# A change to a kernel

A Trainium2 kernel in raw Bass. Each change is traced through the code before it is run; then its result is given, and at the end why.

## The inputs

From the reference program:

~~~python
kernel_name = 'mk_gnn_ffn_d2_gnn_r8_ac5d8b'
~~~

The reference program's inputs, by name, type and shape:

~~~text
x: float32 [1250, 1024]
src: int32 [41250]
dst: int32 [41250]
edge_weight: float32 [41250]
L0_gnn_bias: float32 [1024]
L0_ffn_wg: float32 [1024, 8]
L0_ffn_w1: float32 [8, 1024, 512]
L0_ffn_b1: float32 [8, 512]
L0_ffn_w2: float32 [8, 512, 1024]
L0_ffn_b2: float32 [8, 1024]
L1_gnn_W: float32 [1024, 1024]
L1_gnn_b: float32 [1024]
L1_ffn_w1: float32 [4096, 1024]
L1_ffn_w2: float32 [1024, 4096]
~~~

## The kernel

This version passes the check below. Parts that the changes do not touch are left out, as marked.

~~~python
from contextlib import ExitStack
import concourse.bass as bass
from concourse import mybir
F32 = mybir.dt.float32
F16 = mybir.dt.float16
F8 = mybir.dt.float8e4
I32 = mybir.dt.int32
I16 = mybir.dt.int16
U32 = mybir.dt.uint32
ALU = mybir.AluOpType
ACT = mybir.ActivationFunctionType
AX = mybir.AxisListType
P = 128
N = 1250
D = 1024
NT = (N + P - 1) // P
LAST = N - (NT - 1) * P
NP = NT * P
KD = D // P
# ... lines 20 to 36 left out
FH = 4096
KF = FH // P
# ... lines 39 to 45 left out
    def __init__(self, eng, sem, base=0):
        self.eng, self.sem, self.base, self.n = eng, sem, base, 0
# ... lines 48 to 54 left out
def build_kernel(nc, x_in, src_in, dst_in, ew_in, bias0_in, wg_in, w1_in, b1_in, w2_in, b2_in,
                 gw_in, gb_in, f1_in, f2_in, out):
    ctx = ExitStack()
    with ctx:
# ... lines 59 to 68 left out
        def sb(area, name, shape, dt):
            n = 1
            for d in shape[1:]:
                n *= d
            size = (n * (2 if dt == F16 else 1 if dt == F8 else 4) + 31) // 32 * 32
            off = cur[area]
            cur[area] = off + size
            assert cur[area] <= lim[area], (area, name, cur[area] - lim[area])
            return nc.alloc_sbuf_tensor_at(name, shape, dt, offset=off)
        def restart(area, off):
            cur[area] = off
        def sem(name):
            return ctx.enter_context(nc.semaphore(name))
        x = sb("x", "x", [P, NT, D], F32)
        id16 = sb("misc", "id16", [P, P], F16)
        id32 = sb("misc", "id32", [P, P], F32)
        tri = sb("misc", "tri", [P, P], F16)
        ones16 = sb("misc", "ones16", [P, P], F16)
        ones32 = sb("misc", "ones32", [P, P], F32)
        bias_b = sb("misc", "bias_b", [P, D], F32)
        stats = sb("misc", "stats", [P, 2, 6], F32)
        mv_one = sb("misc", "mv_one", [P, 2], F32)
        mv = sb("misc", "mv", [P, NT, 2], F32)
        rstd = sb("misc", "rstd", [P, NT], F32)
        rtmp = sb("misc", "rtmp", [P, 2], F32)
        consts = sb("misc", "consts", [P, 4], F32)
        rounds_i = sb("misc", "rounds_i", [1, 2], I32)
        abs_acc = sb("misc", "abs_acc", [P, 32], F32)
        sw = sb("misc", "sw", [P, 8], F32)
        gates = sb("misc", "gates", [P, 2, NT], F32)
        slot_i = sb("misc", "slot_i", [P, 2 * NT], I32)
        tok_i = sb("misc", "tok_i", [P, 3 * NE], I32)
        b1c = sb("misc", "b1c", [P, NE, KH], F32)
        dinv = sb("misc", "dinv", [P, 3, NT], F32)
        fs = sb("misc", "fs", [P, 2, 16], F32)
        hm = sb("misc", "hm", [P, 2, 8], F32)
        wg32 = sb("misc", "wg32", [P, KD, NE], F32)
        wgs = sb("misc", "wgs", [P, KD, 2 * NE], F16)
        misc_mark = cur["misc"]
        w_at = sb("misc", "w_at", [P, 2, 2], F32)
        w_mid = sb("misc", "w_mid", [P, 2], F32)
        w_neg = sb("misc", "w_neg", [P, 2], F32)
        offs = sb("misc", "offs", [P, 4], F32)
        cur0 = sb("misc", "cur0", [P, 2], F32)
        start_f = sb("misc", "start_f", [P, 2], F32)
        nom = sb("misc", "nom", [P, 2], F32)
        far = sb("misc", "far", [P, 2], F32)
        pos = sb("misc", "pos", [P, 2], F32)
        idx_i = sb("misc", "idx_i", [P, 2], I32)
        zero = sb("misc", "zero", [P, 1], F32)
        flag = sb("misc", "flag", [P, 8], F32)
        flag16 = sb("misc", "flag16", [P, 2], F16)
# ... lines 121 to 125 left out
        restart("ln", OFF_LN)
# ... lines 127 to 130 left out
        restart("ln", OFF_LN)
# ... lines 132 to 136 left out
        wt_h = sb("big", "wt_h", [P, KD, D], F16)
        wt_l = sb("big", "wt_l", [P, KD, D], F16)
        abs_in = sb("big", "abs_in", [P, 2, 2048], F32)
        g_dst = sb("big", "g_dst", [P, 2, CAPW], I32)
        g_src = sb("big", "g_src", [P, 2, CAPW], I32)
        g_w = sb("big", "g_w", [P, 2, CAPW], F32)
        s_hi = sb("big", "s_hi", [P, CAPW], I32)
        s_lo = sb("big", "s_lo", [P, CAPW], I32)
        k_q = sb("big", "k_q", [P, CAPW], F32)
        k_v = sb("big", "k_v", [P, CAPW], F32)
        k_t = sb("big", "k_t", [P, CAPW], F32)
        k_z = sb("big", "k_z", [P, CAPW], F32)
        iota_f = sb("big", "iota_f", [P, CAPW], F32)
        tab = sb("big", "tab", [P, 2, 4, 2 * P], F16)
        iota_j = sb("big", "iota_j", [P, P, SLOTS], F16)
        big_mark = cur["big"]
        o_src = sb("big", "o_src", [P, 2, 2 * WB // SLOTS, P, SLOTS], F16)
        o_key = sb("big", "o_key", [P, 2, 2 * WB // SLOTS, 156, SLOTS], F16)
        restart("big", big_mark)
        nat_i = sb("big", "nat_i", [P, 3, P + 1], I32)
        nat_h = sb("big", "nat_h", [P, 3, P + 2], F16)
        nat_e = sb("big", "nat_e", [P, 3, 2], F32)
        thr = sb("big", "thr", [P, NTH], F16)
        under = sb("big", "under", [P, 3, NTH], F16)
        edge = sb("big", "edge", [P, 3, NTH], F16)
        lt = sb("big", "lt", [P, 4, P], F32)
        inv = sb("big", "inv", [P, 3, P], F16)
        restart("big", OFF_BIG)
        wstage = sb("big", "wstage", [P, 4, 2048], F32)
        w1h = sb("big", "w1h", [P, KD, HID], F16)
        w1l = sb("big", "w1l", [P, KD, HID], F16)
        w2h = sb("big", "w2h", [P, KH, D], F16)
        w2l = sb("big", "w2l", [P, KH, D], F16)
        xdh = sb("big", "xdh", [P, KD, CAP], F16)
        xdl = sb("big", "xdl", [P, KD, CAP], F16)
        hth = sb("big", "hth", [P, KH, CAP], F16)
        htl = sb("big", "htl", [P, KH, CAP], F16)
        ht32 = sb("big", "ht32", [P, 2, CAP], F32)
# ... lines 175 to 180 left out
        restart("ln", OFF_LN)
        lmax = sb("ln", "lmax", [P, NT, 8], F32)
        lidx = sb("ln", "lidx", [P, NT, 8], U32)
        lidf = sb("ln", "lidf", [P, NT, 8], F32)
        mask = sb("ln", "mask", [P, 2, NT, NE], F16)
        tot_e = sb("ln", "tot_e", [P, NE, 2 * NT], F32)
        scan_o = sb("ln", "scan_o", [P, NE, 2 * NT], F32)
        loc3 = sb("ln", "loc3", [P, 2 * NT, NE], F32)
        rt = sb("ln", "rt", [P, 12, 2 * NT], F32)
        oh_lo = sb("ln", "oh_lo", [P, 2 * NT, P], F16)
        oh_hi = sb("ln", "oh_hi", [P, 2 * NT, 3 * NE], F16)
        oh_hi2 = sb("ln", "oh_hi2", [P, 2 * NT, 3 * NE], F16)
        restart("big", OFF_HS)
        xs_all = sb("big", "xs_all", [P, NT, 2 * D], F16)
        restart("big", OFF_BIG)
        gwt_h = sb("big", "gwt_h", [P, KD, D], F16)
        gwt_l = sb("big", "gwt_l", [P, KD, D], F16)
        h32 = sb("big", "h32", [P, D], F32)
        back_a = sb("big", "back_a", [P, 3, D], F32)
        restart("big", END - 4 * D)
        back_b = sb("big", "back_b", [P, D], F32)
        back = [back_a[:, 0, :], back_a[:, 1, :], back_a[:, 2, :], back_b[:, :]]
        restart("big", OFF_HS)
        hs_h = sb("big", "hs_h", [P, NT, D], F16)
        hs_l = sb("big", "hs_l", [P, NT, D], F16)
        restart("big", OFF_HS)
        gnat = sb("big", "gnat", [P, 2, D], F32)
        gnh = sb("big", "gnh", [P, 2, D], F16)
        gnl = sb("big", "gnl", [P, 2, D], F16)
        cur["wide"] = OFF_LN
        w1q = sb("wide", "w1q", [P, KD, FH], F8)
        w2q = sb("wide", "w2q", [P, KF, D], F8)
        stage_mark = cur["wide"]
        fnat_a = sb("wide", "fnat_a", [P, 3, D], F32)
        fnat = [fnat_a[:, 0, :], fnat_a[:, 1, :], fnat_a[:, 2, :], bias_b[:, :]]
        restart("misc", misc_mark)
        fq = sb("misc", "fq", [P, 2, D], F16)
        fneg = sb("misc", "fneg", [P, 2, D], F8)
        restart("wide", stage_mark)
        xn_f = sb("wide", "xn_f", [P, 2, D], F32)
        xq = sb("wide", "xq", [P, 2, D], F16)
        cur["late"] = OFF_AT
        hf = sb("late", "hf", [P, 2, FH], F32)
        restart("big", OFF_HS)
        hq = sb("big", "hq", [P, FH], F16)
        hqt = sb("big", "hqt", [P, KF, P], F16)
        out_t = sb("big", "out_t", [P, 2, D], F32)
        xqt = sb("big", "xqt", [P, 2, KD, P], F16)
        ps = ctx.enter_context(nc.psum_tensor("ps", [P, 8, 512], F32))
        def bank16(b):
# ... lines 231 to 236 stand in the diff
        s_x = sem("s_x")
        s_bias = sem("s_bias")
        s_b1 = sem("s_b1")
        s_wg = sem("s_wg")
        s_absin = [sem(f"s_absin{u}") for u in range(2)]
        s_const = sem("s_const")
        s_iota = sem("s_iota")
        s_dv = sem("s_dv")
        s_zero = sem("s_zero")
        s_nat = sem("s_nat")
        s_nil = sem("s_nil")
        s_edge = sem("s_edge")
        s_off = sem("s_off")
        s_flag = sem("s_flag")
        s_flagp = sem("s_flagp")
        s_rows = sem("s_rows")
        s_small = sem("s_small")
        s_idx = sem("s_idx")
        s_gat = [sem("s_gat0"), sem("s_gat1")]
        s_slo = sem("s_slo")
        s_pka = sem("s_pka")
        s_sq = sem("s_sq")
        s_pk = sem("s_pk")
        s_gen = sem("s_gen")
        s_batch = sem("s_batch")
        s_bev = sem("s_bev")
        s_piece = sem("s_piece")
        s_pa = sem("s_pa")
        s_pd = sem("s_pd")
        s_key = sem("s_key")
        s_kd = sem("s_kd")
        s_built = sem("s_built")
        s_absr = sem("s_absr")
# ... lines 270 to 290 left out
        s_toki = sem("s_toki")
        s_wst = [sem(f"s_wst{i}") for i in range(4)]
        s_wh = sem("s_wh")
        s_wl = sem("s_wl")
        s_g = [sem(f"s_gx{i}") for i in range(3)]
        s_gth, s_gtl = sem("s_gth"), sem("s_gtl")
        s_gch, s_gcl = sem("s_gch"), sem("s_gcl")
        s_g1 = sem("s_g1")
        s_g1r = sem("s_g1r")
        s_hh = sem("s_hh")
        s_hl = sem("s_hl")
        s_g2 = sem("s_g2")
        s_g2r = sem("s_g2r")
        s_b2 = sem("s_b2")
        s_eout = [sem("s_eout0"), sem("s_eout1")]
        s_back = [sem(f"s_back{i}") for i in range(4)]
        s_mix = sem("s_mix")
        s_gn = [sem("s_gn0"), sem("s_gn1")]
        s_gnh, s_gnl = sem("s_gnh"), sem("s_gnl")
        s_wtp = sem("s_wtp")
        s_wth, s_wtl = sem("s_wth"), sem("s_wtl")
        s_deg = sem("s_deg")
        s_degp = sem("s_degp")
        s_dinv = sem("s_dinv")
        s_dinv2 = sem("s_dinv2")
        s_hsh, s_hsl = sem("s_hsh"), sem("s_hsl")
        s_agg = sem("s_agg")
        s_aggread = sem("s_aggread")
        s_swp = sem("s_swp")
        s_swm = sem("s_swm")
        s_fn = [sem(f"s_fn{i}") for i in range(4)]
        s_fneg = sem("s_fneg")
        s_fq = sem("s_fq")
        s_ft = sem("s_ft")
# ... lines 325 to 337 stand in the diff
        s_held = sem("s_held")
        block = ctx.enter_context(nc.Block())
        R_GNN0, R_MOE, R_LIN1 = 0, NT, 2 * NT
        def parts(n, u):
            if isinstance(n, int) and R_MOE <= n < R_LIN1:
                return xs_all[:, n - R_MOE, 0:D], xs_all[:, n - R_MOE, D:2 * D]
            return xh[:, u, :], xl[:, u, :]
        def last_of(i, n, k=1):
            return isinstance(i, int) and i >= n - k
        def hold(eng):
            eng.sem_inc(s_held, 1)
        def pairs(eng, body, n=NT, peeled=2):
            if peeled < n:
                with eng.Fori(0, (n - peeled) // 2) as j:
                    for u in range(2):
                        body(2 * j + u, u)
            for i in range(n - peeled, n):
                body(i, i % 2)
        def ring(b):
            return slice(b * WB * WIN % RING, b * WB * WIN % RING + WB * WIN)
        def place(t, part):
            return 2 + 3 * t + part if t < KD else 2 + 3 * KD + 2 * (t - KD) + (part + 1) // 2
        PLACES = 2 + 3 * KD + 2 * (NT - KD)
        KSTEPS = 18
        def piece(pos):
            return slice(4 + 2 * (pos % 2), 6 + 2 * (pos % 2))
        @block.sync
        def _(sp):
            for u in range(2):
                sp.sem_inc(s_eout[u], 16)
                sp.sem_inc(s_out[u], 16)
            last_row = (ROWS - 1) * P
            for a in range(2):
# ... lines 371 to 388 left out
            with sp.Fori(0, sp.value_load(rounds_i[0:1, 0:1], min_val=1, max_val=FINAL)) as r:
# ... lines 390 to 393 left out
                hold(sp)
# ... lines 395 to 397 left out
            with sp.Fori(0, 8) as j:
# ... lines 399 to 414 left out
            sp.wait_ge(s_toki, 1)
            sp.wait_ge(s_xstore, 16 * NT)
            sp.dma_start(b2b[:, :], b2_in[0].partition_broadcast(P)).then_inc(s_b2, 16)
            expert_rows = eo_d.rearrange("(e s) d -> e s d", e=NE)
            def expert(e, ep):
                if not last_of(e, NE):
                    for q in range(4):
                        sp.wait_ge(s_wl, 4 * e + q + 1)
                        expert_piece(e + 1, q)
                for s in range(3):
                    u = (ep + s) % 2
                    sp.wait_ge(s_g2r, 3 + 6 * e + 2 * s + 2)
                    sp.dma_start(expert_rows[e][s * P:s * P + SM[s], :], eo[0:SM[s], u, :]).then_inc(s_eout[u], 16)
                if not last_of(e, NE):
                    sp.dma_start(b2b[:, :], b2_in[e + 1].partition_broadcast(P)).then_inc(s_b2, 16)
            pairs(sp, expert, NE)
            sp.dma_start(bias_b[:, :], gb_in.partition_broadcast(P)).then_inc(s_bias, 16)
            w1rows = gw_in.rearrange("(t p) d -> t p d", p=P)
            def w1_rows(i, u):
                sp.wait_ge(s_gnl, i + 1)
                sp.dma_start(gnat[:, u, :], w1rows[i]).then_inc(s_gn[u], 16)
            pairs(sp, w1_rows, KD)
            sp.wait_ge(s_mix, 2 * NT)
            sp.wait_ge(s_mmread, 2 + R_LIN1 + NT)
            f1v = f1_in.rearrange("(j u p) d -> j u p d", p=P, u=4)
            f2v = f2_in.rearrange("(j u p) (b d) -> b j u p d", p=P, u=4, b=4)
            with sp.Fori(0, KD) as j:
                for u in range(4):
                    sp.wait_ge(s_fq, 4 * j + u + 1)
                    sp.dma_start(fnat[u], f1v[j, u]).then_inc(s_fn[u], 16)
            for b in range(4):
                with sp.Fori(0, 2) as j:
                    for u in range(4):
# ... lines 448 to 460 stand in the diff
        @block.gpsimd
        def _(pool):
            g = nc.gpsimd
            ok = dict(allow_small_or_imprecise_dtypes=True)
            g.iota(thr[:, :], [[WIN, NTH]], base=0, channel_multiplier=0, **ok).then_inc(s_iota, 1)
            g.iota(nat_h[:, :, P + 1], [[P, 3]], base=0, channel_multiplier=1, **ok).then_inc(s_iota, 1)
            g.iota(w_at[:, :, :], [[WIN, 2], [WIN * P, 2]], base=0, channel_multiplier=WIN, **ok).then_inc(s_iota, 1)
            g.memset(zero[:, :], 0.0).then_inc(s_nil, 1)
            g.memset(at_h[:, :, :].rearrange("p t c -> p (t c)").bitcast(F32), 0.0).then_inc(s_zero, 1)
            g.iota(iota_f[:, :], [[1, CAPW]], base=0, channel_multiplier=0, **ok).then_inc(s_iota, 1)
            g.memset(ones16[:, :], 1.0).then_inc(s_iota, 1)
            g.iota(iota_j[:, :, :], [[1, P], [0, SLOTS]], base=0, channel_multiplier=0, **ok).then_inc(s_iota, 1)
            pool.wait_ge(s_iota, 6)
            g.affine_select(out=id16[:, :], in_=ones16[:, :], pattern=[[-1, P]], compare_op=ALU.is_equal,
                            fill=0.0, base=0, channel_multiplier=1).then_inc(s_iota, 1)
            def gather(n):
                pool.wait_ge(s_idx, n + 1)
                hold(pool)
                for k in range(2):
                    for tile, edge_in in ((g_dst, dst_in), (g_src, src_in), (g_w, ew_in)):
                        pool.indirect_dma_start(out=tile[:, k, :], out_offset=None, in_=edge_in.rearrange("(e o) -> e o", o=1),
                                                in_offset=bass.IndirectOffsetOnAxis(ap=idx_i[:, k:k + 1], axis=0)
                                                ).then_inc(s_gat[k], 16)
            gather(0)
            g.memset(x[:, NT - 1, :], 0.0).then_inc(s_const, 1)
            for k, v in enumerate((LN_EPS, -0.5, SX, 1.0)):
                g.memset(consts[:, k:k + 1], v).then_inc(s_const, 1)
            g.memset(ones32[:, :], 1.0).then_inc(s_const, 1)
            pool.wait_ge(s_const, 6)
            g.affine_select(out=id32[:, :], in_=ones32[:, :], pattern=[[-1, P]], compare_op=ALU.is_equal,
                            fill=0.0, base=0, channel_multiplier=1).then_inc(s_const, 1)
            g.affine_select(out=tri[:, :], in_=ones16[:, :], pattern=[[1, P]], compare_op=ALU.is_ge,
                            fill=0.0, base=0, channel_multiplier=-1).then_inc(s_const, 1)
# ... lines 494 to 504 left out
            with pool.Fori(0, more) as r:
                gather(r + 1)
            for k in range(2):
                pool.wait_ge(s_gat[k], 48 * more + 48)
                hold(pool)
# ... lines 510 to 558 left out
            with pool.Fori(0, NT) as i:
                rstd_tile(3 * NT + i, i, 3)
        @block.tensor
        def _(pe):
            mm, tr = nc.tensor.matmul, nc.tensor.transpose
# ... lines 564 to 570 left out
            for shift in range(2):
                for k in range(2):
                    for a in range(3):
                        last = mm(ps[:, shift, 130 * k:130 * k + 130], edge[:, a, P * k + shift:P * k + shift + P],
# ... lines 575 to 578 left out
            mm(ps[0:1, 7, 0:2], flag16[:, 0:1], ones16[:, 0:2], start=True, stop=True).then_inc(s_flagp, 1)
            def tables(r, k):
                pe.wait_ge(s_pk, 2 * r + k + 1)
                pe.wait_ge(s_pd, PLACES * r + k + 1)
                for a in range(4):
                    for c in range(2):
                        last = tr(bank16(piece(k).start)[:, a * CAPW + c * P:a * CAPW + (c + 1) * P],
                                  pk[:, k, a, c * P:(c + 1) * P], id16[:, :])
                last.then_inc(s_piece, 1)
            def batch(r, b):
# ... lines 589 to 592 left out
                for w in range(WB):
                    bank, col = 2 * u + w // 4, w % 4 * P
                    for c in range(2):
                        one_src = o_src[:, u, (2 * w + c) // SLOTS, :, (2 * w + c) % SLOTS]
                        one_key = o_key[:, u, (2 * w + c) // SLOTS, :, (2 * w + c) % SLOTS]
                        last = mm(ps[:, bank, col:col + keys], one_src, one_key[:, 0:keys], start=(w % 4 == 0 and c == 0),
                                  stop=(w % 4 == 3 and c == 1 and b >= W_BATCHES), skip_group_check=True)
                        if b < W_BATCHES:
                            last = mm(ps[:, bank, col + NT * WIN:col + keys], one_src, one_key[:, keys:156], start=False,
                                      stop=(w % 4 == 3 and c == 1), skip_group_check=True)
                last.then_inc(s_batch, 1)
            def counts(r, t, part):
# ... lines 605 to 610 left out
                flat = ps[:, banks, :].rearrange("p b c -> p (b c)")
                for old in (at_h, at_l):
                    for h in range(first * P, past * P, 512):
                        n = min(512, past * P - h)
                        mm(flat[:, h - first * P:h - first * P + n], id16[:, :], old[:, t, h:h + n],
                           start=(old is at_h), stop=False, skip_group_check=True)
                for k in range(first, past):
                    last = mm(flat[:, (k - first) * P:(k - first + 1) * P], st_c[:, k, dst], id16[:, :], start=False,
                              stop=(k % 4 == 3 or k == past - 1), skip_group_check=True)
                last.then_inc(s_piece, 1)
            def weights(r, t):
# ... lines 622 to 626 left out
                flat = ps[:, banks, :].rearrange("p b c -> p (b c)")
                for old in (wt_h, wt_l):
                    for h in range(0, D, 512):
                        mm(flat[:, h:h + 512], id16[:, :], old[:, t, h:h + 512], start=(old is wt_h), stop=False,
                           skip_group_check=True)
                for k in range(KD):
                    last = mm(flat[:, k * P:(k + 1) * P], st_w[:, k, dst], id32[:, :], start=False, stop=(k % 4 == 3),
# ... lines 634 to 637 left out
            with pe.Fori(0, pe.value_load(rounds_i[0:1, 0:1], min_val=1, max_val=FINAL)) as r:
# ... lines 639 to 656 left out
            def transposes(n, u):
# ... lines 658 to 661 left out
                for k in range(KD):
                    last = tr(bank16(4)[:, k * P:(k + 1) * P], hi[:, k * P:(k + 1) * P], id16[:, :])
# ... lines 664 to 667 left out
                for k in range(KD):
                    last = tr(bank16(5)[:, k * P:(k + 1) * P], lo[:, k * P:(k + 1) * P], id16[:, :])
                last.then_inc(s_tl, 1)
            def product(n, u, rh, rl):
# ... lines 672 to 674 left out
                for k in range(KD):
                    for a, (lhs, rhs) in enumerate(((xth, rh), (xth, rl), (xtl, rh))):
                        for h in range(2):
                            last = mm(ps[:, 2 * u + h, :], lhs[:, u, k, :], rhs[:, k, h * 512:(h + 1) * 512],
                                      start=(k == 0 and a == 0), stop=(k == KD - 1 and a == 2))
                last.then_inc(s_mm, 1)
            def normalised(r, body, peeled=2):
                transposes(r, 0)
                def step(i, u):
                    if not last_of(i, NT):
                        transposes(r + i + 1, 1 - u)
                    body(i, u)
                pairs(pe, step, peeled=peeled)
# ... lines 688 to 690 left out
            def logits_of(i, u):
# ... lines 692 to 695 left out
                for k in range(KD):
                    for a, lhs in enumerate((xth, xtl)):
                        last = mm(ps[:, 6 + u, 0:2 * NE], lhs[:, u, k, :], wgs[:, k, :],
# ... lines 699 to 703 left out
            mm(ps[:, 0, 0:2 * NT * NE], tri[:, :], masks, start=True, stop=True)
            mm(ps[:, 1, 0:2 * NT * NE], ones16[:, :], masks, start=True, stop=True).then_inc(s_cum, 1)
            pe.wait_ge(s_ohr, 1)
            for n in range(2 * NT):
                last = mm(ps[:, 2, 0:3 * NE], oh_lo[:, n, :], oh_hi2[:, n, :], start=(n == 0), stop=(n == 2 * NT - 1))
            last.then_inc(s_tok, 1)
            pe.wait_ge(s_toki, 1)
            def gathered(e, s):
                m, n = SM[s], 3 * e + s
                pe.wait_ge(s_g[s], 16 * e + 16)
                for part, (b, read, done) in enumerate(((4, s_gch, s_gth), (5, s_gcl, s_gtl))):
                    pe.wait_ge(read, n + 1)
                    hold(pe)
                    for k in range(KD):
                        c = part * D + k * P
                        last = tr(bank16(b)[:, k * P:k * P + m], gx[0:m, s, c:c + P], id16[0:m, 0:m])
                    last.then_inc(done, 1)
            def expert(e, ep):
# ... lines 722 to 724 left out
                for hb in range(KH):
                    pe.wait_ge(s_g1r, 4 * e + hb + 1)
                    for k in range(KD):
                        for a, (lhs, rhs) in enumerate(((w1h, xdh), (w1h, xdl), (w1l, xdh))):
                            last = mm(ps[:, 6 + hb % 2, 0:CAP], lhs[:, k, hb * P:(hb + 1) * P], rhs[:, k, :],
# ... lines 730 to 732 left out
                for s in range(3):
                    m = SM[s]
                    for h in range(2):
                        if not last_of(e, NE) and 2 * s + h < 3:
                            gathered(e + 1, 2 * s + h)
                        pe.wait_ge(s_g2r, 6 * e + 2 * s + h + 1)
                        for k in range(KH):
                            if s == 0 and h == 0:
                                pe.wait_ge(s_hl, 2 + 4 * e + k + 1)
                                hold(pe)
                            for a, (lhs, rhs) in enumerate(((hth, w2h), (hth, w2l), (htl, w2h))):
                                last = mm(ps[0:m, (2 * s + h) % 3, :], lhs[:, k, s * P:s * P + m],
# ... lines 745 to 749 left out
            pairs(pe, expert, NE)
            def w1_t(i, u):
                pe.wait_ge(s_gnh, i + 1)
                pe.wait_ge(s_wth, i + 1)
                for k in range(KD):
                    tr(bank16(4)[:, k * P:(k + 1) * P], gnh[:, u, k * P:(k + 1) * P], id16[:, :])
                pe.wait_ge(s_gnl, 2 + i + 1)
                pe.wait_ge(s_wtl, i + 1)
                for k in range(KD):
                    last = tr(bank16(5)[:, k * P:(k + 1) * P], gnl[:, u, k * P:(k + 1) * P], id16[:, :])
                last.then_inc(s_wtp, 1)
            pairs(pe, w1_t, KD)
            for i in range(NT):
                for b in range(NT):
                    for a, t in enumerate((at_h, at_l)):
                        last = mm(ps[:, 6, i:i + 1], t[:, b, i * P:(i + 1) * P], ones16[:, 0:1],
                                  start=(b == 0 and a == 0), stop=(b == NT - 1 and a == 1))
            last.then_inc(s_deg, 1)
            pe.wait_ge(s_swp, 1)
            mm(ps[:, 7, 0:2], ones32[:, :], sw[:, 0:2], start=True, stop=True).then_inc(s_swm, 1)
            pe.wait_ge(s_wth, 1 + KD)
            pe.wait_ge(s_wtl, 1 + KD)
            normalised(R_LIN1, lambda i, u: product(R_LIN1 + i, u, gwt_h, gwt_l))
            pe.wait_ge(s_hsh, NT)
            pe.wait_ge(s_hsl, 1 + NT)
            def weight_piece(n):
                pe.wait_ge(s_fq, 4 + n + 1)
                pe.wait_ge(s_fc, n + 1)
                for k in range(KD):
                    last = tr(bank16(4 + n % 4)[:, k * P:(k + 1) * P], fq[:, n % 2, k * P:(k + 1) * P], id16[:, :])
                last.then_inc(s_ft, 1)
            for i in range(NT):
                u = i % 2
                pe.wait_ge(s_aggread, i + 1)
                for a, rhs in enumerate((hs_h, hs_l)):
                    for h in range(2):
                        mm(ps[:, 2 * u + h, :], id16[:, :], rhs[:, i, h * 512:(h + 1) * 512], start=(a == 0), stop=False)
                for b in range(NT):
                    for a, (lhs, rhs) in enumerate(((at_h, hs_h), (at_h, hs_l), (at_l, hs_h))):
                        for h in range(2):
                            last = mm(ps[:, 2 * u + h, :], lhs[:, b, i * P:(i + 1) * P], rhs[:, b, h * 512:(h + 1) * 512],
                                      start=False, stop=(b == NT - 1 and a == 2))
                    if i < 8 and b >= 2:
# ... lines 793 to 803 stand in the diff
                    for k in range(KD):
                        last = mm(ps[:, n % 4, :], xqt[:, u, k, :], w1q[:, k, n * 512:(n + 1) * 512],
# ... lines 806 to 829 stand in the diff
            ffn_in(0, 0)
            ffn_in(1, 1)
            ffn_out(0)
            def ffn(i, u):
                ffn_in(i + 1, 1 - u)
                ffn_out(i)
            with pe.Fori(0, NT // 2 - 1) as j:
                ffn(2 * j + 1, 1)
                ffn(2 * j + 2, 0)
            ffn_out(NT - 1)
        @block.scalar
        def _(act):
            cp = nc.scalar.activation
            act.sem_inc(s_bev, 2)
            act.sem_inc(s_absr, 2)
            act.sem_inc(s_abs, 2)
            act.sem_inc(s_gch, 1)
            act.sem_inc(s_g1r, 2)
            act.sem_inc(s_wth, 1)
            act.sem_inc(s_fc, 4)
            act.sem_inc(s_ge, 4)
            def packed(r, k):
                act.wait_ge(s_gat[k], 48 * r + 48)
                cp(pk[:, k, 2, :], g_w[:, k, :], ACT.Copy, scale=SW).then_inc(s_pka, 1)
                act.wait_ge(s_slo, 2 * r + k + 1)
                cp(pk[:, k, 1, :], s_lo[:, :], ACT.Copy).then_inc(s_pka, 1)
            def batch(r, b):
                u = b % 2
                act.wait_ge(s_batch, 1 + NB * r + b + 1)
                if b < WB:
                    act.wait_ge(s_piece, 1 + PLACES * r)
                else:
                    act.wait_ge(s_piece, 2 + PLACES * r + place(((b - WB + 1) * WB * WIN - 1) // P, 2))
                sums = ps[:, 2 * u:2 * u + 2, :].rearrange("p b (w c) -> p (b w) c", c=P)
                low = sums[:, :, 0:NT * WIN].rearrange("p w (k j) -> p k w j", j=WIN)
                done = cp(st_c[:, :, ring(b)].rearrange("p k (w j) -> p k w j", j=WIN), low, ACT.Copy)
                if b < W_BATCHES:
                    top = sums[:, :, NT * WIN:(NT + KD) * WIN].rearrange("p w (k j) -> p k w j", j=WIN)
                    done = cp(st_w[:, :, ring(b)].rearrange("p k (w j) -> p k w j", j=WIN), top, ACT.Copy)
                done.then_inc(s_bev, 1)
            def abs_round(r, m):
                act.wait_ge(s_absinr[m % 2], 128 * r + 16 * (m // 2) + 16)
                cp(abs_in[:, m % 2, :], abs_in[:, m % 2, :], ACT.Abs, accum_out=abs_acc[:, m:m + 1]).then_inc(s_absr, 1)
            def abs_piece(m, u):
                act.wait_ge(s_absin[u], 8 * m - 8 * u + 16)
                hold(act)
                cp(abs_in[:, u, :], abs_in[:, u, :], ACT.Abs, accum_out=abs_acc[:, bass.ds(16 + m, 1)]).then_inc(s_abs, 1)
            def counts(r, t, part):
# ... lines 878 to 880 left out
                flat = ps[:, piece(pos), :].rearrange("p b c -> p (b c)")
                cp(at_h[:, t, first * P:past * P], flat[:, 0:(past - first) * P], ACT.Copy).then_inc(s_pa, 1)
            def weights(r, t):
                pos = place(t, 1)
                act.wait_ge(s_piece, 1 + PLACES * r + pos + 1)
                cp(wt_h[:, t, :], ps[:, piece(pos), :].rearrange("p b c -> p (b c)"), ACT.Copy).then_inc(s_pa, 1)
            act.wait_ge(s_nil, 1)
            for old in (wt_h, wt_l):
                cp(old[:, :, :].rearrange("p t d -> p (t d)").bitcast(F32), zero[:, 0:1].to_broadcast([P, KD * D // 2]),
                   ACT.Copy).then_inc(s_zero, 1)
            act.wait_ge(s_iota, 4)
            act.wait_ge(s_rows, 1)
            with act.Fori(0, act.value_load(rounds_i[0:1, 0:1], min_val=1, max_val=FINAL)) as r:
                act.wait_ge(s_idx, r + 1)
                for k in range(2):
                    cp(seen[:, k, :], iota_f[:, :], ACT.Square, bias=far[:, k:k + 1]).then_inc(s_sq, 1)
# ... lines 897 to 915 left out
            def high(n, u):
                act.wait_ge(s_xn, n + 1)
                cp(parts(n, u)[0], xn[:, u, :], ACT.Copy).then_inc(s_xh, 1)
            def copy_high(n, u):
                act.wait_ge(s_th, n + 1)
                cp(xth[:, u, :, :].rearrange("p k c -> p (k c)"), bank16(4), ACT.Copy).then_inc(s_xth, 1)
            def normalised(r, body):
# ... lines 923 to 925 left out
                def step(i, u):
                    if not last_of(i, NT):
                        act.wait_ge(s_mm, r + i + 1)
                        copy_high(r + i + 1, 1 - u)
                    if not last_of(i, NT, 2):
# ... lines 931 to 933 left out
                pairs(act, step)
            act.wait_ge(s_built, 1)
            def gnn0(i, u):
                if not last_of(i, NT, 2):
# ... lines 938 to 951 left out
            cp(rt[:, 1, 0:NT], rt[:, 0, 0:NT], ACT.Exp).then_inc(s_ex, 1)
            b1s = b1c[:, :, :].rearrange("p e h -> p (e h)")
            def split_high(e, q):
                act.wait_ge(s_wst[q], 16 * e + 16)
                w = w1h[:, 4 * q:4 * q + 4, :] if q < 2 else w2h[:, 2 * q - 4:2 * q - 2, :]
                cp(w.rearrange("p k h -> p (k h)"), wstage[:, q, :], ACT.Copy, scale=SW).then_inc(s_wh, 1)
            def gathered(e):
                for s in range(3):
                    m = SM[s]
                    act.wait_ge(s_gth, 3 * e + s + 1)
                    cp(xdh[:, :, s * P:s * P + m], bank16(4).rearrange("p (k c) -> p k c", k=KD)[:, :, 0:m],
                       ACT.Copy).then_inc(s_gch, 1)
            def expert(e, ep):
                for hb in range(KH):
# ... lines 966 to 969 left out
                    cp(ht32[:, hb % 2, :], ps[:, 6 + hb % 2, 0:CAP], ACT.Relu, bias=b1s[:, bass.ds(4 * e + hb, 1)],
                       scale=SH / (SX * SW)).then_inc(s_g1r, 1)
                    act.wait_ge(s_g1r, 2 + 4 * e + hb + 1)
                    cp(hth[:, hb, :], ht32[:, hb % 2, :], ACT.Copy).then_inc(s_hh, 1)
                if not last_of(e, NE):
# ... lines 975 to 982 left out
            act.wait_ge(s_toki, 1)
            act.wait_ge(s_xstore, 16 * NT)
            act.wait_ge(s_small, 2)
            gathered(0)
            for q in range(2, 4):
                split_high(0, q)
            pairs(act, expert, NE)
            act.wait_ge(s_g2, 1 + 6 * NE)
            def w1_high(i, u):
                act.wait_ge(s_gn[u], 8 * i - 8 * u + 16)
                act.wait_ge(s_wtp, i + 1)
                cp(gnh[:, u, :], gnat[:, u, :], ACT.Copy, scale=SW).then_inc(s_gnh, 1)
            w1_high(0, 0)
            def w1_part(i, u):
                if not last_of(i, KD):
                    w1_high(i + 1, 1 - u)
                act.wait_ge(s_wtp, 2 + i + 1)
                cp(gwt_h[:, :, bass.ds(i * P, P)], bank16(4).rearrange("p (k c) -> p k c", k=KD), ACT.Copy).then_inc(s_wth, 1)
            pairs(act, w1_part, KD)
            def h_high(i, u):
                act.wait_ge(s_mmread, 2 + R_LIN1 + i + 1)
                flat = hs_h[:, :, :].rearrange("p t d -> p (t d)")
                cp(flat[:, bass.ds(i * D, D)], h32[:, :], ACT.Copy, scale=dinv[:, 1, bass.ds(i, 1)]).then_inc(s_hsh, 1)
            act.wait_ge(s_dinv2, 2)
            normalised(R_LIN1, h_high)
            act.wait_ge(s_mm, 1 + R_LIN1 + NT)
            act.wait_ge(s_hsl, 1 + NT)
            for n in range(64):
                act.wait_ge(s_ft, 2 + n + 1)
                if n < 32:
                    part = w1q[:, :, n * P:(n + 1) * P]
                else:
                    b, o = (n - 32) // 8, (n - 32) % 8
# ... lines 1016 to 1042 stand in the diff
            steps = Steps(dve, s_dv)
            def do(ins):
                steps.inc(ins)
                steps.wait()
            dve.sem_inc(s_batch, 1)
            dve.sem_inc(s_pd, 2)
            dve.sem_inc(s_mmread, 2)
            dve.sem_inc(s_gcl, 1)
            dve.sem_inc(s_hl, 2)
            dve.sem_inc(s_g2r, 3)
            dve.sem_inc(s_gnl, 2)
            dve.sem_inc(s_hsl, 1)
            dve.sem_inc(s_wtl, 1)
            dve.sem_inc(s_aggread, 2)
            dve.sem_inc(s_fq, 4)
            dve.sem_inc(s_hq, 2)
            v.memset(nat_i[:, 2, :], 2047).then_inc(s_pad, 1)
            v.memset(at_l[:, :, :].rearrange("p t c -> p (t c)").bitcast(F32), 0.0).then_inc(s_zero, 1)
            steps.inc(v.memset(nom[:, :], -1.0))
            steps.inc(v.memset(far[:, :], 1e4))
            steps.inc(v.memset(pos[:, :], 0.0))
            dve.wait_ge(s_edges, 16 * 4)
            v.tensor_copy(nat_h[:, :, 0:P + 1], nat_i[:, :, :]).then_inc(s_nat, 1)
            do(v.tensor_copy(nat_e[:, :, :], nat_i[:, :, 0:P + 1:P]))
            do(v.memset(nat_e[0:1, 0, 0:1], -1.0))
            dve.wait_ge(s_iota, 3)
            for a in range(3):
                steps.inc(v.tensor_scalar(under[:, a, :], thr[:, :], nat_e[:, a, 0:1], None, ALU.is_gt))
            steps.wait()
            for a in range(3):
                last = v.scalar_tensor_tensor(out=edge[:, a, :], in0=thr[:, :], scalar=nat_e[:, a, 1:2], in1=under[:, a, :],
                                              op0=ALU.is_le, op1=ALU.mult)
            last.then_inc(s_edge, 1)
            steps.inc(v.tensor_scalar(w_mid[:, :], w_at[:, 0, :], (WIN - 1) / 2, None, ALU.add))
            steps.inc(v.tensor_scalar(w_neg[:, :], w_at[:, 0, :], -1.0, 1.0, ALU.mult, ALU.add))
            def first_edges(shift):
                dve.wait_ge(s_off, shift + 1)
                for k in range(2):
                    steps.inc(v.tensor_scalar(lt[:, 2 * shift + k, :], ps[:, shift, 130 * k:130 * k + P], w_at[:, shift, k:k + 1],
# ... lines 1082 to 1084 left out
                do(v.scalar_tensor_tensor(out=offs[:, 2 * shift:2 * shift + 2], in0=ps[:, shift, P + 1:2 * P + 4:P + 2],
# ... lines 1086 to 1098 left out
            do(v.tensor_scalar(flag[0:1, 1:2], ps[0:1, 7, 0:1], 0.0, float(FINAL - 1), ALU.is_gt, ALU.mult))
# ... lines 1100 to 1108 left out
            def statistics(n, i):
                hold(dve)
# ... lines 1111 to 1113 left out
                hold(dve)
# ... lines 1115 to 1146 left out
            def table(r, k):
                dve.wait_ge(s_piece, 1 + PLACES * r + k + 1)
                v.tensor_copy(tab[:, k, :, :].rearrange("p a (w c) -> p a w c", c=2),
                              bank16(piece(k).start).rearrange("p (a c w) -> p a w c", a=4, c=2)).then_inc(s_pd, 1)
# ... lines 1151 to 1176 left out
            def counts_low(r, t, part):
# ... lines 1178 to 1180 left out
                hold(dve)
                flat = ps[:, piece(pos_), :].rearrange("p b c -> p (b c)")
                v.tensor_tensor(at_l[:, t, first * P:past * P], flat[:, 0:(past - first) * P], at_h[:, t, first * P:past * P],
                                ALU.subtract, saturate=False).then_inc(s_pd, 1)
            def weights_low(r, t):
                pos_ = place(t, 1)
                dve.wait_ge(s_pa, (PLACES - 2) * r + pos_ - 1)
                v.tensor_tensor(wt_l[:, t, :], ps[:, piece(pos_), :].rearrange("p b c -> p (b c)"), wt_h[:, t, :],
                                ALU.subtract).then_inc(s_pd, 1)
            dve.wait_ge(s_iota, 6)
            with dve.Fori(0, dve.value_load(rounds_i[0:1, 0:1], min_val=1, max_val=FINAL)) as r:
# ... lines 1192 to 1232 left out
            def copy_low(n, u):
                dve.wait_ge(s_tl, n + 1)
                v.tensor_copy(xtl[:, u, :, :].rearrange("p k c -> p (k c)"), bank16(5)).then_inc(s_xtl, 1)
            def normalised(r, body, peeled=2):
# ... lines 1237 to 1241 left out
                def step(i, u):
                    if not last_of(i, NT):
                        dve.wait_ge(s_mm, r + i + 1)
                        copy_low(r + i + 1, 1 - u)
                    if not last_of(i, NT, 2):
# ... lines 1247 to 1249 left out
                pairs(dve, step, peeled=peeled)
            def pair_banks(u):
                return ps[:, 2 * u:2 * u + 2, :].rearrange("p b c -> p (b c)")
            def gnn0(i, u):
# ... lines 1254 to 1258 left out
                statistics(10 + i if last_of(i, NT, 3) else 3 + 2 * i, i)
                if not last_of(i, NT, 3):
# ... lines 1261 to 1264 left out
            def logits_of(i, u):
                dve.wait_ge(s_mm, 1 + R_MOE + i + 1)
                v.tensor_reduce(logits[:, i, :], ps[:, 6 + u, 0:2 * NE].rearrange("p (a e) -> p e a", a=2), AX.X,
# ... lines 1268 to 1312 left out
            do(v.tensor_copy(tot_e[:, :, :], ps[:, 1, 0:2 * NT * NE].rearrange(by_e, e=NE)))
# ... lines 1314 to 1316 left out
            do(v.scalar_tensor_tensor(out=loc3[:, :, :], in0=ps[:, 0, 0:2 * NT * NE].rearrange("p (n e) -> p n e", e=NE),
# ... lines 1318 to 1345 left out
            v.tensor_copy(tok_i[:, :], ps[:, 2, 0:3 * NE]).then_inc(s_toki, 1)
# ... lines 1347 to 1353 left out
            def gathered(e, s):
                m = SM[s]
                dve.wait_ge(s_gtl, 3 * e + s + 1)
                v.tensor_copy(xdl[:, :, s * P:s * P + m],
                              bank16(5).rearrange("p (k c) -> p k c", k=KD)[:, :, 0:m]).then_inc(s_gcl, 1)
            def result_rows(e, ep, s, h):
# ... lines 1360 to 1364 left out
                v.scalar_tensor_tensor(out=eo[0:m, u, cols], in0=ps[0:m, (2 * s + h) % 3, :], scalar=1.0 / (SH * SW),
                                       in1=b2b[0:m, cols], op0=ALU.mult, op1=ALU.add).then_inc(s_g2r, 1)
            def expert(e, ep):
# ... lines 1368 to 1370 left out
                more = not last_of(e, NE)
# ... lines 1372 to 1398 left out
            pairs(dve, expert, NE)
# ... lines 1400 to 1405 left out
            def w1_part(i, u):
                if not last_of(i, KD):
                    w1_low(i + 1, 1 - u)
                dve.wait_ge(s_wtp, 2 + i + 1)
                v.tensor_copy(gwt_l[:, :, bass.ds(i * P, P)], bank16(5).rearrange("p (k c) -> p k c", k=KD)).then_inc(s_wtl, 1)
            pairs(dve, w1_part, KD)
# ... lines 1412 to 1419 left out
            v.tensor_scalar(dinv[:, 1, :], ps[:, 6, 0:NT], 1.0, None, ALU.add).then_inc(s_degp, 1)
# ... lines 1421 to 1427 left out
            do(v.tensor_scalar(sw[:, 2:4], ps[:, 7, 0:2], 1.0 / (D * FH), Q_EPS, ALU.mult, ALU.max))
# ... lines 1429 to 1433 left out
            def lin1(i, u):
                if not last_of(i, NT, 3):
# ... lines 1436 to 1465 left out
                v.scalar_tensor_tensor(out=fq[:, n % 2, :], in0=fnat[n % 4], scalar=sw[:, 4 + m:5 + m],
                                       in1=fneg[:, n % 2, :], op0=ALU.is_gt, op1=ALU.subtract).then_inc(s_fq, 1)
            below(0)
            for i in range(8):
                for k in range(8):
                    weight_piece(8 * i + k)
                    if k == 2 and i > 0:
                        agg(i - 1, (i - 1) % 2)
            qsteps = Steps(dve, s_dq)
            def dq(ins):
                qsteps.inc(ins)
                qsteps.wait()
            def quantise(i, u):
                qsteps.at(0 if isinstance(i, int) and i == 0 else 10 * i - 5)
                dve.wait_ge(s_rstd, 3 * NT + i + 1)
                one = bass.ds(i, 1)
                dq(v.tensor_scalar(xn_f[:, u, :], x[:, i, :], mv[:, i, 0:1], rstd[:, one], ALU.subtract, ALU.mult))
                dq(v.tensor_reduce(fs[:, u, 0:1], xn_f[:, u, :], AX.X, ALU.max, apply_absolute_value=True))
                dq(v.tensor_scalar(fs[:, u, 1:2], fs[:, u, 0:1], Q_EPS, 1.0 / 127.0, ALU.max, ALU.mult))
                v.tensor_tensor(fs[:, u, 3:4], fs[:, u, 1:2], sw[:, 2:3], ALU.mult)
                dq(v.reciprocal(fs[:, u, 2:3], fs[:, u, 1:2]))
                dq(v.tensor_scalar(xn_f[:, u, :], xn_f[:, u, :], fs[:, u, 2:3], MAGIC, ALU.mult, ALU.add))
                v.tensor_scalar(xq[:, u, :], xn_f[:, u, :], -MAGIC, 127.0, ALU.add, ALU.min).then_inc(s_xq, 1)
            def quantise_hidden(i, u):
                qsteps.at(10 * i + 5 if last_of(i, NT) else 10 * i + 10)
                for n in range(8):
                    dve.wait_ge(s_ge, 4 + 8 * i + n + 1)
                    last = v.tensor_reduce(hm[:, u, n:n + 1], hf[:, u, n * 512:(n + 1) * 512], AX.X, ALU.max,
                                           apply_absolute_value=True)
                dq(last)
                dq(v.tensor_reduce(fs[:, u, 8:9], hm[:, u, :], AX.X, ALU.max))
                dq(v.tensor_scalar(fs[:, u, 9:10], fs[:, u, 8:9], Q_EPS, 1.0 / 127.0, ALU.max, ALU.mult))
                v.tensor_tensor(fs[:, u, 11:12], fs[:, u, 9:10], sw[:, 3:4], ALU.mult)
# ... lines 1499 to 1505 stand in the diff
                dve.wait_ge(s_out[u], 8 * i - 8 * u + 16)
                v.scalar_tensor_tensor(out=out_t[:, u, :], in0=ps[:, 4:6, :].rearrange("p b c -> p (b c)"),
                                       scalar=fs[:, u, 11:12], in1=x[:, i, :], op0=ALU.mult, op1=ALU.add).then_inc(s_f2r, 1)
            def ffn(i, u):
                quantise_hidden(i + 1, 1 - u)
                if not last_of(i, NT, 3):
                    quantise(i + 3, 1 - u)
                result(i, u)
            dve.wait_ge(s_ft, 2 + 64)
            agg(NT - 3, 1)
            quantise(0, 0)
            quantise(1, 1)
            agg(NT - 2, 0)
            agg(NT - 1, 1)
            quantise_hidden(0, 0)
            quantise(2, 0)
            with dve.Fori(0, NT // 2 - 2) as j:
                for u in range(2):
                    ffn(2 * j + u, u)
            for i in range(NT - 4, NT - 1):
                ffn(i, i % 2)
            result(NT - 1, (NT - 1) % 2)
_INS = ["x", "src", "dst", "edge_weight", "L0_gnn_bias", "L0_ffn_wg", "L0_ffn_w1", "L0_ffn_b1", "L0_ffn_w2", "L0_ffn_b2",
        "L1_gnn_W", "L1_gnn_b", "L1_ffn_w1", "L1_ffn_w2"]
def kernel(**inputs):
    import numpy as np
    import concourse.bacc as bacc
    from concourse.bass_utils import run_bass_kernel_spmd
    nc = bacc.Bacc("TRN2", target_bir_lowering=False, num_devices=1)
    arrays, args = {}, []
    for name in _INS:
        a = np.ascontiguousarray(inputs[name])
        arrays[f"in_{name}"] = a
        args.append(nc.dram_tensor(f"in_{name}", a.shape, mybir.dt.from_np(a.dtype), kind="ExternalInput").ap())
    out = nc.dram_tensor("out_x", (N, D), F32, kind="ExternalOutput").ap()
# ... lines 1541 to 1543 left out
~~~

## The check

Each version is built for the chip and then run in the instruction-level simulator with its race detector on. The run must end, and the outputs must be finite and agree with the reference within bounds. A version can fail by a data race, a semaphore race, a deadlock, NaN or inf, wrong values, a read of memory that it has not written, or a refusal by the build. The simulator fills memory that was never written with NaN and refuses most reads of bytes that still belong to an earlier tile.

## Change 1, to the kernel above

~~~diff
--- before.py
+++ after.py
@@ -231,6 +231,8 @@
             return ps[:, b, :].bitcast(F16)
         xs_d = nc.dram_tensor("xs_d", [NP, 2 * D], F16).ap()
         eo_d = nc.dram_tensor("eo_d", [NE * CAP, D], F32).ap()
+        xq_d = nc.dram_tensor("xq_d", [2, KD * P, P], F16).ap()
+        hq_d = nc.dram_tensor("hq_d", [2, KF * P, P], F16).ap()
         s_pad = sem("s_pad")
         s_edges = sem("s_edges")
         s_x0 = sem("s_x0")
@@ -325,13 +327,13 @@
         s_fc = sem("s_fc")
         s_dq = sem("s_dq")
         s_xq = sem("s_xq")
+        s_xqs = sem("s_xqs")
         s_xqt = sem("s_xqt")
-        s_xqc = sem("s_xqc")
         s_f1 = sem("s_f1")
         s_ge = sem("s_ge")
         s_hq = sem("s_hq")
+        s_hqs = sem("s_hqs")
         s_hqt = sem("s_hqt")
-        s_hqc = sem("s_hqc")
         s_f2 = sem("s_f2")
         s_f2r = sem("s_f2r")
         s_out = [sem("s_out0"), sem("s_out1")]
@@ -448,13 +450,44 @@
                         sp.wait_ge(s_fq, 32 + 8 * b + 4 * j + u + 1)
                         sp.dma_start(fnat[u], f2v[b, j, u]).then_inc(s_fn[u], 16)
             res = out[0:(NT - 1) * P, :].rearrange("(t p) d -> t p d", p=P)
-            def result(i, u):
+            def input_t(i):
+                u = i % 2
+                sp.wait_ge(s_xq, i + 1)
+                sp.dma_start(xq_d[u].rearrange("(k p) c -> p k c", p=P),
+                             xq[:, u, :].rearrange("p (k c) -> p k c", c=P)).then_inc(s_xqs, 16)
+                if i >= 2:
+                    sp.wait_ge(s_f1, 8 * (i - 2) + 8)
+                sp.wait_ge(s_xqs, 16 * i + 16)
+                sp.dma_start(xqt[:, u, :, :].rearrange("p k c -> p (k c)"), xq_d[u], transpose=True).then_inc(s_xqt, 16)
+                sp.wait_ge(s_xqt, 16 * i + 16)
+            def hidden_rows(i):
+                sp.wait_ge(s_hq, 2 + i + 1)
+                sp.dma_start(hq_d[i % 2].rearrange("(k p) c -> p k c", p=P),
+                             hq[:, :].rearrange("p (k c) -> p k c", c=P)).then_inc(s_hqs, 16)
+            def hidden_t(i):
+                sp.wait_ge(s_hqs, 16 * i + 16)
+                sp.dma_start(hqt[:, :, :].rearrange("p k c -> p (k c)"), hq_d[i % 2], transpose=True).then_inc(s_hqt, 16)
+                sp.wait_ge(s_hqt, 16 * i + 16)
+            def result(i):
+                u = i % 2
                 sp.wait_ge(s_f2r, i + 1)
-                if last_of(i, NT):
+                if i == NT - 1:
                     sp.dma_start(out[(NT - 1) * P:N, :], out_t[0:LAST, u, :]).then_inc(s_out[u], 16)
                 else:
                     sp.dma_start(res[i], out_t[:, u, :]).then_inc(s_out[u], 16)
-            pairs(sp, result)
+            input_t(0)
+            input_t(1)
+            hidden_rows(0)
+            hidden_t(0)
+            input_t(2)
+            for i in range(NT):
+                if i + 1 < NT:
+                    hidden_rows(i + 1)
+                if i + 3 < NT:
+                    input_t(i + 3)
+                result(i)
+                if i + 1 < NT:
+                    hidden_t(i + 1)
             for u in range(2):
                 sp.wait_ge(s_eout[u], 16 + 16 * 3 * NE // 2)
                 sp.wait_ge(s_out[u], 16 + 16 * NT // 2)
@@ -793,11 +826,7 @@
                         weight_piece(8 * i + b - 2)
                 last.then_inc(s_agg, 1)
             def ffn_in(i, u):
-                pe.wait_ge(s_xq, i + 1)
-                for k in range(KD):
-                    last = tr(bank16(6)[:, k * P:(k + 1) * P], xq[:, u, k * P:(k + 1) * P], id16[:, :])
-                last.then_inc(s_xqt, 1)
-                pe.wait_ge(s_xqc, i + 1)
+                pe.wait_ge(s_xqt, 16 * i + 16)
                 for n in range(8):
                     pe.wait_ge(s_ge, 8 * i + n + 1)
                     hold(pe)
@@ -806,24 +835,14 @@
                                   start=(k == 0), stop=(k == KD - 1))
                     last.then_inc(s_f1, 1)
             def ffn_out(i):
-                def hidden_t(q):
-                    for k in range(KD):
-                        last = tr(bank16(7 - q % 2)[:, k * P:(k + 1) * P], hq[:, (8 * q + k) * P:(8 * q + k + 1) * P], id16[:, :])
-                    last.then_inc(s_hqt, 1)
-                pe.wait_ge(s_hq, 2 + i + 1)
-                hidden_t(0)
-                hidden_t(1)
                 if not isinstance(i, int) or i > 0:
                     pe.wait_ge(s_f2r, i)
-                for q in range(4):
-                    pe.wait_ge(s_hqc, 4 * i + q + 1)
-                    hold(pe)
-                    if 1 <= q <= 2:
-                        hidden_t(q + 1)
-                    for k in range(8 * q, 8 * q + 8):
-                        for h in range(2):
-                            last = mm(ps[:, 4 + h, :], hqt[:, k, :], w2q[:, k, h * 512:(h + 1) * 512],
-                                      start=(k == 0), stop=(k == KF - 1))
+                pe.wait_ge(s_hqt, 16 * i + 16)
+                hold(pe)
+                for k in range(KF):
+                    for h in range(2):
+                        last = mm(ps[:, 4 + h, :], hqt[:, k, :], w2q[:, k, h * 512:(h + 1) * 512],
+                                  start=(k == 0), stop=(k == KF - 1))
                 last.then_inc(s_f2, 1)
             pe.wait_ge(s_fc, 4 + 64)
             pe.wait_ge(s_aggread, 2 + NT)
@@ -1016,27 +1035,15 @@
                     part = w2q[:, 8 * b:8 * b + 8, o * P:(o + 1) * P]
                 cp(part, bank16(4 + n % 4).rearrange("p (k c) -> p k c", k=KD), ACT.Copy, saturate=False).then_inc(s_fc, 1)
             def ffn_in(i, u):
-                act.wait_ge(s_xqt, i + 1)
-                cp(xqt[:, u, :, :].rearrange("p k c -> p (k c)"), bank16(6), ACT.Copy).then_inc(s_xqc, 1)
                 act.wait_ge(s_hq, i + 1)
                 for n in range(8):
                     act.wait_ge(s_f1, 8 * i + n + 1)
                     cp(hf[:, u, n * 512:(n + 1) * 512], ps[:, n % 4, :], ACT.Gelu, scale=fs[:, u, 3:4]).then_inc(s_ge, 1)
-            def ffn_out(i):
-                for q in range(4):
-                    act.wait_ge(s_hqt, 4 * i + q + 1)
-                    cp(hqt[:, 8 * q:8 * q + 8, :].rearrange("p k c -> p (k c)"), bank16(7 - q % 2), ACT.Copy).then_inc(s_hqc, 1)
             act.wait_ge(s_fc, 4 + 64)
             act.wait_ge(s_agg, NT)
-            ffn_in(0, 0)
-            ffn_in(1, 1)
-            ffn_out(0)
-            with act.Fori(0, NT // 2 - 1) as j:
-                ffn_in(2 * j + 2, 0)
-                ffn_out(2 * j + 1)
-                ffn_in(2 * j + 3, 1)
-                ffn_out(2 * j + 2)
-            ffn_out(NT - 1)
+            with act.Fori(0, NT // 2) as j:
+                ffn_in(2 * j, 0)
+                ffn_in(2 * j + 1, 1)
         @block.vector
         def _(dve):
             v = nc.vector
@@ -1499,7 +1506,7 @@
                 dq(v.reciprocal(fs[:, u, 10:11], fs[:, u, 9:10]))
                 dq(v.tensor_scalar(hf[:, u, :], hf[:, u, :], fs[:, u, 10:11], MAGIC, ALU.mult, ALU.add))
                 if not isinstance(i, int) or i > 0:
-                    dve.wait_ge(s_hqt, 4 * i)
+                    dve.wait_ge(s_hqs, 16 * i)
                 v.tensor_scalar(hq[:, :], hf[:, u, :], -MAGIC, 127.0, ALU.add, ALU.min).then_inc(s_hq, 1)
             def result(i, u):
                 dve.wait_ge(s_f2, i + 1)
~~~

### Trace

1. The diff, in order.
   - DRAM scratch `xq_d` [2, 1024, 128] and `hq_d` [2, 4096, 128], both F16, are added.
   - Semaphores `s_xqs`, `s_hqs` replace `s_xqc`, `s_hqc`.
   - SP gains `input_t`, `hidden_rows`, `hidden_t` and an unrolled loop with `result`. They touch `xq`, `xqt`, `hq`, `hqt`.
   - PE `ffn_in` and `ffn_out` lose their transposes (banks 6 and 7) and wait on `s_xqt` and `s_hqt` in sixteens.
   - ACT loses its copies into `xqt` and `hqt`, and its FFN loop becomes `Fori(0, NT // 2)`.
   - DVE `quantise_hidden` waits `s_hqs >= 16 * i` in place of `s_hqt >= 4 * i`.

2. Layout. Does the DRAM trip give the same `xqt`? The store puts `xq[p, k*128+c]` at `xq_d[u][k*128+p, c]`. The transpose of [1024, 128] gives row c, column k*128+p, so `xqt[c, u, k, p] = xq[p, k*128+c]`. The old PE transpose gave the same. `hq_d` with 32 blocks follows the same rule. The layout is right.

3. Operand legality. The Trainium skill's DMA page asks of a DMA transpose: issue from SP or ACT, a 2-byte dtype, an SBUF destination, 32-byte alignment and a partition dim in sixteens. Here SP issues, the dtype is F16, `sb` rounds sizes to 32, and 1024, 4096 and 128 are multiples of 16. Both sides have equal dtypes. All transposes come from SP and each is followed by a wait for its full count, so no second transposing stream is printed. This closes.

4. DRAM ordering. Does a transpose read `xq_d` before the store lands? `sp.wait_ge(s_xqs, 16 * i + 16)` stands between them: 16 at i=0, 32 at i=1, 160 at i=9. Each wait comes before the next store, so no two increments mix. For `hq_d`, `hidden_rows(i+1)` follows the `s_hqs` wait of `hidden_t(i)`, so only one store is outstanding. Slot reuse in `hq_d[i % 2]` comes after `s_hqt >= 16*i+16`. These are sound.

5. Steady reuse of `xqt`. `input_t(2)` waits `s_f1 >= 8`, `input_t(5)` waits 32 and `input_t(9)` waits 64. PE adds 8 per tile from zero, so tile i-2 has been fully read. Reuse of `xq`: `quantise(i + 3, 1 - u)` overwrites tile i+1's slot, after `quantise_hidden(i + 1, ...)` waited for all of that tile's `s_ge`. That implies `s_f1`, then PE's `s_xqt` wait, then SP's `s_xqs` wait. Both reuses are ordered.

6. Reuse of `hq` and `hqt`. DVE writes `hq` for tile i after `s_hqs >= 16*i`, so the stores of tiles 0 to i-1 have ended. `hidden_t(i + 1)` follows `result(i)`, whose `s_f2r >= i+1` follows DVE's wait on `s_f2`, hence all PE reads of `hqt` for tile i. Ordered for i=0, 4 and 8.

7. Deadlock trial.
   - SP: `input_t(0)`, `input_t(1)`, then `hidden_rows(0)` at `s_hq >= 3`, which DVE gives once `s_ge` reaches 12. PE reaches that with `s_xqt` 16.
   - `input_t(2)` needs `s_xq` 3, given by `quantise(2, 0)` after `quantise_hidden(0, 0)`.
   - Trip 0 needs `s_hq` 4, then `s_xq` 4, then `s_f2r` 1. DVE runs `quantise_hidden(1)`, `quantise(3)`, `result(0)` in that order, and PE `ffn_out(0)` needs only `s_hqt` 16.
   - ACT's `s_hq >= i+1` for tile 2 is 3, met by tile 0.
   - Trip 9 does only `result(9)`.
   
   No cycle shows.

8. First use of `xqt`. Who owned the bytes before? `restart("big", OFF_HS)` precedes `hs_h`, `hs_l`, and again `hq`, `hqt`, `out_t`, `xqt`. NT is 10. `hs_h` takes offsets 0 to 20480 and `hs_l` 20480 to 40960, at 2048 bytes per tile. `hq` is 0 to 8192, `hqt` to 16384, `out_t` to 24576, and `xqt` 24576 to 28672. So `xqt[:, 0]` lies on `hs_l[:, 2, :]` (24576 to 26624), and `xqt[:, 1]` on `hs_l[:, 3, :]`.

9. Who reads those bytes last? PE's aggregation for every i from 0 to 9 runs `for b in range(NT)` with `(at_h, hs_l)` and `rhs[:, b, ...]`, so tiles i=8 and i=9 still read b=2 and b=3. `s_agg` reaches 10 only after i=9. The old writer of `xqt`, ACT, sat after `act.wait_ge(s_agg, NT)`. That line remains on ACT, but the write has moved to SP.

10. Does SP wait for that by another route? Its last printed waits before `input_t(0)` are `s_mix`, `s_mmread` (2+20+10) and `s_fq` up to 64, then `s_xq >= 1`. For i < 2 the `s_f1` wait is skipped. None names `s_agg`. The `s_xq` increment comes from `quantise(0, 0)`, which DVE runs after `dve.wait_ge(s_ft, 2 + 64)` and `agg(NT - 3, 1)`, but before `agg(NT - 2, 0)` and `agg(NT - 1, 1)`. The last weight piece is at i=7, b=9, so `s_ft` 66 says only that PE got that far in tile 7.

11. Could `agg(7)` imply the end of PE's tile 9? Its body is left out, but PE's tile 9 waits `s_aggread >= 10`. With the start value 2, that needs eight tiles read, `agg(7)` included. Thus `agg(7)` cannot wait for tile 9. `quantise(0)` also waits `s_rstd >= 31` from Pool. The body of `rstd_tile` is left out; the printed lines give no link from it to `s_agg` 10.

12. Timing. After `agg(7)`, tiles 8 and 9 still have 64 matmuls of 512 columns each, minus what has already run. The skill's TensorE page puts an isolated warm one near 216 ns, so a tile is roughly 14 µs. `quantise(0)` is a few 1024-element Vector ops, then a small store and a transpose. The write to `xqt` can land while PE reads `hs_l`, and no printed wait orders the two on any schedule. `input_t(1)` has the same exposure.

13. Is `hqt` or `out_t` exposed likewise? `hidden_t(0)` follows `s_hq`, from `quantise_hidden(0, 0)`, which follows `agg(NT - 1, 1)` on DVE. That one is ordered, as is `out_t`. PSUM banks 6 and 7 merely lose users.

14. Forecast: the layout, counts and rotation hold. The first `xqt` transposes on SP write over `hs_l` tiles 2 and 3 while PE's last aggregations may still read them. A race detector should report this unordered pair before any comparison of values, and wrong values would only follow from it.

Verdict before the run: it fails with a data race (chance of passing: 5 in 100).

### Result

The version failed with a data race.

~~~text
RaceCondition: Single-core race (core 0)
WRITE(xqt_174) without proper synchronization with prior op READ(hs_l_159) which is PE instruction #5791, but this WRITE is only synchronized with PE instructions through #5772. The current op is SDMA packets on HWDGE queue of SP (qSPDynamicHW) engines 0,1,2,3,4,5,6,7,8,9,10,11,12,13,14,15 (#190 on engine 0).
Prior Instruction I-6320 :  PE Matmult out=[dt.float32@ps_set:[[4096, 128], [1, 512]]] in=[dt.float16@hs_l_159_set+2048:[[10240, 128], [1, 512]], dt.float16@at_h_99_set+3584:[[12800, 128], [1, 128]]] start_tensor_calc=False stop_tensor_calc=False tile_size=(128, 128) tile_position=(0, 0) 
Current Instruction I-739 :  SP DmaTransposeAnt wait:S[s_xqs]>=16 out=[dt.float16@xqt_174_set:[[2048, 128], [1, 1024]]] in=[dt.float16@xq_d_set:[[128, 1024], [1, 128]]] tile_src_rows=16 tile_src_cols=128  update:S[s_xqt]+=16
~~~

## Trying a fix

Step 10 found it: I-739, waiting `s_xqs` 16, writes `xqt_174` over `hs_l_159`; the reader is PE #5791, while SP is synchronized only through PE #5772. SP needs ACT's old `s_agg` wait before `input_t(0)`, which also covers `input_t(1)`.

~~~diff
--- before.py
+++ after.py
@@ -476,4 +476,5 @@
                 else:
                     sp.dma_start(res[i], out_t[:, u, :]).then_inc(s_out[u], 16)
+            sp.wait_ge(s_agg, NT)
             input_t(0)
             input_t(1)
~~~

PE gives `s_agg` its tenth increment on the last matmul of tile 9, after every read of `hs_l`, so both first transposes become ordered. No deadlock should follow: tile 9 needs `s_aggread` 10, which DVE supplies through `agg(7)` before `quantise(0, 0)`, and no aggregation step waits for these SP transfers. The later counts and slot reuses recount as ordered. What remains is a fault in the transposed data or in left-out lines. Chance of passing: 88 in 100.

The patched version passed the check.

The run confirms that `sp.wait_ge(s_agg, NT)` orders both first transposes after the last aggregation reads; the patched version was not run on a chip. It cures the fault and keeps the whole change. It also holds back the two stores into `xq_d`, which touch no byte of `hs_l`. Placed in `input_t` just before the first transpose, the wait would leave only the store of `input_t(0)` free to overlap, since the store of `input_t(1)` comes after `sp.wait_ge(s_xqt, 16 * i + 16)` for tile 0; that place was not run.

## Why change 1 failed

The deciding rule comes from the code and the message: where the last reader and the new writer of overlapping bytes are on different engines, something must order the reader before the writer, here a wait. Before the change ACT filled `xqt`, behind its own `act.wait_ge(s_agg, NT)`, and a wait on one engine holds back nothing that another engine issues, unless that other engine waits for something issued behind it. The Trainium skill's architecture page calls unsynchronised access to the same memory a real hazard, so a chip could aggregate corrupted `hs_l` (not run).

The trace in hindsight. Steps 8 to 11 decided it and hold: the byte layout, the guard left behind on ACT, and an `s_aggread` count that needs only tiles 0 to 7.

The bodies of `agg` and `rstd_tile` are left out. Steps 10, 11 and 13 rest partly on them, and the failing run shows that neither carried an order through the reported read to SP. The 14 µs estimate in step 12 was not timed.

The pass agrees with steps 2 to 7 on layout, counts and deadlock in the simulator.

To carry over. When a buffer's write moves to another engine's queue, list the waits that stood before the old writer, and for each earlier tenant of the bytes check that its last read is ordered before the new writer's first write.
